# A change to a kernel

A Trainium2 kernel in raw Bass for eight cores. Each change is traced through the code before it is run; then its result is given, and at the end why.

## The inputs

From the reference program:

~~~python
kernel_name = 'mk_sandwich_d1_jaxref_1024_9f6f2f'
~~~

The reference program's inputs, by name, type and shape, before any split over the cores:

~~~text
L0_attn_x: float32 [8, 2048, 1024]
L0_attn_ln1_w: float32 [1024]
L0_attn_ln1_b: float32 [1024]
L0_attn_Wqk: float32 [256, 1024]
L0_attn_bqk: float32 [256]
L0_attn_Wv: float32 [2048, 1024]
L0_attn_bv: float32 [2048]
L0_attn_Wg: float32 [2048, 1024]
L0_attn_bg: float32 [2048]
L0_attn_Wo: float32 [1024, 2048]
L0_attn_bo: float32 [1024]
L0_attn_ln2_w: float32 [1024]
L0_attn_ln2_b: float32 [1024]
L0_attn_gamma: float32 [4, 256]
L0_attn_beta: float32 [4, 256]
L0_attn_pos_emb: float32 [65]
L0_ffn_W_fc: float32 [4096, 1024]
L0_ffn_b_fc: float32 [4096]
L0_ffn_A_fc: float32 [16, 1024]
L0_ffn_B_fc: float32 [4096, 16]
L0_ffn_W_proj: float32 [1024, 4096]
L0_ffn_b_proj: float32 [1024]
L0_ffn_A_proj: float32 [16, 4096]
L0_ffn_B_proj: float32 [1024, 16]
~~~

## The kernel

This version passes the check below. Parts that the changes do not touch are left out, as marked.

~~~python
import math
import numpy as np
import concourse.bass as bass
import concourse.mybir as mybir
from concourse.bass_utils import run_bass_kernel_spmd
F32 = mybir.dt.float32
BF16 = mybir.dt.bfloat16
I32 = mybir.dt.int32
AX = mybir.AxisListType.X
AF = mybir.ActivationFunctionType
OP = mybir.AluOpType
NCORES = 8
T = 2048
D = 1024
DQK = 256
E = 2048
FF = 4096
G = 64
NT = T // 128
ND = D // 128
NF = FF // 128
EPS = 1e-5
PI = math.pi
INV2PI = 1.0 / (2.0 * PI)
PI_LO = float(np.nextafter(np.float32(np.pi), np.float32(0.0)))
LORA_SCALING = 2.0
MAGIC = float(1.5 * 2 ** 23)
RSQRT_BITS = float(0x5f3759df)
PORD = list(range(16, 20)) + list(range(24, 32)) + list(range(16)) + \
    list(range(20, 24))
HEAD_ORDER = (3, 0, 2, 1)
def proj_after(o1):
    return o1 >= 4 and o1 % 3 != 0
NP1 = sum(proj_after(o) for o in range(NF))
class Count:
    def __init__(self):
        self.n = 0
    def up(self):
        self.n += 1
        return 1
def build_nc():
    nc = bass.Bass("TRN2", target_bir_lowering=False)
    dr = lambda name, shape, dt, kind: nc.dram_tensor(name, shape, dt, kind=kind).ap()
    x_h = dr("x", [T, D], F32, "ExternalInput")
    wqk_h = dr("wqk", [128, 8 * DQK], F32, "ExternalInput")
    wv_h = dr("wv", [4, 128, 8 * 512], F32, "ExternalInput")
# ... lines 47 to 61 left out
    scr_q = nc.dram_tensor("scr_q", [2, 128], F32, kind="Internal").ap()
    x2_scr = nc.dram_tensor("scr_x2", [T, D], BF16, kind="Internal").ap()
    KB = 1024
    RU = 16512
    RW = RU + 64 * KB
    RY = RW + 64 * KB
    RX = RY + 32 * KB
    RS = RX + 16 * KB
    RC = RS + 16 * KB
    def at(name, cols, dt, offset):
        return nc.alloc_sbuf_tensor_at(name, [128, cols], dt, offset=offset)
    U = at("U", 32768, BF16, RU)
    H = at("H", 32768, BF16, RU)
    TAB = at("TAB", 32768, BF16, RU)
    ZX = at("ZX", 32768, BF16, RU)
    ANG = at("ANG", 16384, F32, RU)
    TABv = TAB[:, :].rearrange("p (k s c) -> p k s c", k=4, s=16)
    ANGv = ANG[:, :].rearrange("p (k s c) -> p k s c", k=4, s=8)
    TURN = ANGv[:, :, 2, :]
    RND = ANGv[:, :, 3, :]
    M1 = TABv[:, 0:2, 15, :]
    M2 = TABv[:, 2:4, 15, :]
    def u_at(k, ei):
        return U[:, (k * 16 + ei) * 512:(k * 16 + ei + 1) * 512]
    def zx_at(t):
        i = t % 8
        o = ((i // 2) * 16 + 11 + 2 * (i % 2)) * 512
        return ZX[:, o:o + 1024]
    V = at("V", 8192, BF16, RW)
    WA = at("WA", 4096, BF16, RW + 16 * KB)
    WC = at("WC", 4096, BF16, RW + 24 * KB)
    LKT = at("LKT", 4096, BF16, RW + 32 * KB)
    WB = at("WB", 4096, BF16, RW + 40 * KB)
    LQ = at("LQ", 4096, BF16, RW + 48 * KB)
    ATT = at("ATT", 2048, BF16, RW + 56 * KB)
    LINKV = at("LINKV", 1024, BF16, RW + 60 * KB)
    WQK = at("WQK", 2048, BF16, RW + 60 * KB)
    XB = at("XB", 3 * 1024, BF16, RW)
    ZT = at("ZT", 2 * 1024, BF16, RW + 6 * KB)
    OL = at("OL", 1024, BF16, RW + 10 * KB)
    Z2 = at("Z2", 2 * 1024, BF16, RW + 12 * KB)
    WF = WB
    WPJ = at("WPJ", 32 * 1024, BF16, RW)
    WPX = at("WPX", 4 * 1024, BF16, RX)
    WOX = at("WOX", 8 * 1024, BF16, RX)
    def wpj_at(f):
        if 20 <= f < 24:
            return WPX[:, (f - 20) * 1024:(f - 19) * 1024]
        return WPJ[:, f * 1024:(f + 1) * 1024]
    def wo_at(ei):
        if ei < 8:
            return WOX[:, ei * 1024:(ei + 1) * 1024]
        w = WC if ei < 12 else WA
        return w[:, (ei % 4) * 1024:(ei % 4 + 1) * 1024]
    Y = at("Y", 16384, BF16, RY)
    OUT = at("OUT", 2 * 1024, F32, RY)
    X2T = at("X2T", 2 * 1024, BF16, RY + 8 * KB)
    def y_at(h, c, lo, n):
        o = (h * 8 + c) * 1024 + lo
        return Y[:, o:o + n]
    QK = at("QK", 2 * 1024, BF16, RX)
    UB = at("UB", 2 * 1024, BF16, RX + 4 * KB)
    LKF = at("LKF", 1024, BF16, RX + 8 * KB)
    QQ = at("QQ", 1024, BF16, RX + 10 * KB)
    QKK = at("QKK", 1024, BF16, RX + 12 * KB)
    SQ = at("SQ", 256, F32, RX + 14 * KB)
    BPJ = at("BPJ", 1024, BF16, RX + 8 * KB)
    APJ = at("APJ", 1024, BF16, RX + 10 * KB)
    BPJF = at("BPJF", 1024, F32, RX + 12 * KB)
    STG = at("STG", 4 * 1024, F32, RS)
    def stg_at(n):
        return STG[:, (n % 4) * 1024:(n % 4 + 1) * 1024]
    pos = [RC]
    def const(name, cols, dt):
        size = cols * (4 if dt == F32 else 2)
        t = at(name, cols, dt, pos[0])
        pos[0] += (size + 31) // 32 * 32
        return t
# ... lines 140 to 142 left out
    BRW = const("BRW", 1024, BF16)
    BFCT = const("BFCT", 2048, BF16)
    AFC = const("AFC", 256, BF16)
    IDON = const("IDON", 256, BF16)
    IDENT = IDON[:, 0:128]
    ONES = IDON[:, 128:256]
    COLS = const("COLS", 146, F32)
    LN1W = COLS[:, 0:8]
    LN1B = COLS[:, 8:16]
    GAMT = COLS[:, 16:24]
    BETT = COLS[:, 24:32]
    BQK = COLS[:, 32:34]
    BGC = COLS[:, 34:50]
    BFCC = COLS[:, 50:82]
    BIAS64 = COLS[:, 82:146]
    PIDX = const("PIDX", 1, F32)
    FREQ = const("FREQ", 1, F32)
    HPI = const("HPI", 1, F32)
    EPSC = const("EPSC", 1, F32)
    NHALF = const("NHALF", 4, F32)
    E16 = const("E16", 1, F32)
    NE16 = const("NE16", 1, F32)
    PSC = const("PSC", 1, F32)
    ST6 = const("ST6", 4 * 12, F32)
    MV = const("MV", 2 * 8, F32)
    VR = const("VR", 2 * 4, F32)
    RV = const("RV", 2 * 4, F32)
    LA = const("LA", 2 * 4, F32)
    LB = const("LB", 2 * 4, F32)
    NM = const("NM", 2 * 4, F32)
    RY0 = const("RY0", 2 * 4, F32)
    RT = const("RT", 2 * 4, F32)
    RYI = RY0.bitcast(I32)
    VRI = VR.bitcast(I32)
    MXP = const("MXP", 64, F32)
    MXC = const("MXC", 2, F32)
    QS = const("QS", 8, F32)
    QS2 = const("QS2", 8, F32)
    FSC = at("FSC", 2 * 128, F32, RC + 4 * KB)
    T2P = at("T2P", 1024, BF16, RC)
    PP = [nc.alloc_psum_tensor("PP%d" % i, [128, 1024], F32) for i in range(4)]
    def bank(b):
        return PP[b // 2][:, (b % 2) * 512:(b % 2 + 1) * 512]
    sm = nc.alloc_semaphore
# ... lines 187 to 192 left out
    stg_s = [sm("staged%d" % i) for i in range(4)]
    wqk_s = sm("ld_wqk")
    wv_s = [sm("ld_wv%d" % i) for i in range(4)]
# ... lines 196 to 200 left out
    x2l_s = [sm("x2_tile0"), sm("x2_tile1")]
    ot_s = [sm("out_stored0"), sm("out_stored1")]
    idx_s = sm("iotas")
    pv = sm("pool_step")
    rs_s = sm("rsqrt_done")
    ms_s = sm("memsets")
    yTmm_s = sm("yT_mm")
    qkmm_s = sm("qk_mm")
    vmm_s = sm("v_mm")
    gmm_s = sm("gate_mm")
# ... lines 211 to 223 left out
    yev_s = sm("yT_out")
    tab_s = sm("sincos")
    qkev_s = sm("qk_out")
    vev_s = sm("v_out")
    gev_s = sm("gate_out")
# ... lines 229 to 237 left out
    bpj_s = sm("bpj_scaled")
    ofin_s = sm("ffn_ln_out")
    dv = sm("dve_step")
    tabr_s = sm("angles")
    guess_s = sm("rsqrt_guess")
    lnv_s = sm("ln_var")
    lnb_s = sm("ln_coefs")
    zdone_s = sm("z_tile")
    rope_s = sm("rope_done")
    lkev_s = sm("lkT_out")
    att_s = sm("att_done")
# ... lines 249 to 256 left out
    with nc.Block() as block:
        @block.sync
        def _(sp):
            for n in range(NT):
                if n >= 4:
                    sp.wait_ge(zdone_s, n - 3)
                sp.dma_start(out=stg_at(n), in_=x_h[n * 128:(n + 1) * 128, :]
                             ).then_inc(stg_s[n % 4], 16)
            for i in range(64):
                if i < 4:
                    sp.wait_ge(zdone_s, 13 + i)
                else:
                    sp.wait_ge(mx_s, i - 3)
                src = wfc_h[i] if i < 32 else wpj_h[i - 32]
                sp.dma_start(out=stg_at(i), in_=src
                             ).then_inc(stg_s[i % 4], 16)
            def spread_max(r):
                sp.wait_ge(mxs_s, r + 1)
                sp.dma_start(out=scr_q[r:r + 1, :].rearrange("o p -> p o"),
                             in_=MXC[:, r:r + 1]).then_inc(qsc_s[r], 16)
                sp.wait_ge(qsc_s[r], 16)
                sp.dma_start(out=FSC[:, r * 128:(r + 1) * 128],
                             in_=scr_q[r:r + 1, :].broadcast_to([128, 128])
                             ).then_inc(qsc_s[r], 16)
            spread_max(0)
            for o1 in range(4):
                sp.wait_ge(mx_s, 61 + o1)
                sp.dma_start(out=stg_at(o1), in_=wfc_h[o1]
                             ).then_inc(stg_s[o1 % 4], 16)
            spread_max(1)
            order = [("f", o1) for o1 in range(4)]
            for o1 in range(4, NF):
                order.append(("f", o1))
                if proj_after(o1):
                    order.append(("p", sum(proj_after(o) for o in range(o1))))
            order += [("p", i) for i in range(NP1, NF)]
            order += [("f", NF + o1) for o1 in range(NF)]
            for n in range(4, len(order)):
                kind, i = order[n - 4]
                sp.wait_ge(q1_s if kind == "f" else q2_s, i + 1)
                kind, i = order[n]
                src = wfc_h[i % NF] if kind == "f" else wpj_h[PORD[i]]
                sp.dma_start(out=stg_at(n), in_=src
                             ).then_inc(stg_s[n % 4], 16)
        @block.gpsimd
        def _(g):
            k_pv = Count()
            def rsqrt(k):
                o = (k % 2) * 4
                y = RY0[:, o:o + 4]
                r = RT[:, o:o + 4]
                g.wait_ge(guess_s, k + 1)
                if k == 0:
                    g.wait_ge(ms_s, 4)
                g.tensor_tensor(out=RV[:, o:o + 4], in0=VR[:, o:o + 4], in1=NHALF[:, :], op=OP.pow).then_inc(rs_s, 1)
            g.iota(PIDX[:, :], [[1, 1]], channel_multiplier=1,
                   allow_small_or_imprecise_dtypes=True).then_inc(idx_s, 1)
            g.dma_start(out=WQK[:, :], in_=wqk_h).then_inc(wqk_s, 16)
            g.memset(HPI[:, :], PI_LO / 2).then_inc(ms_s, 1)
            g.memset(EPSC[:, :], EPS).then_inc(ms_s, 1)
            for r in range(4):
                g.dma_start(out=BRW[32 * r:32 * r + 1, :],
                            in_=bv_h[r // 2:r // 2 + 1, :]
                            ).then_inc(brw_s, 16)
            g.iota(RND, [[512, 4], [1, 512]], channel_multiplier=0,
                   allow_small_or_imprecise_dtypes=True).then_inc(idx_s, 1)
            g.memset(ATT[:, :], 0.0).then_inc(ms_s, 1)
            g.memset(NHALF[:, :], -0.5).then_inc(ms_s, 1)
            g.wait_ge(stg_s[2], 16)
            g.dma_start(out=WA[:, :], in_=wv_h[0]).then_inc(wv_s[0], 16)
            rsqrt(0)
            g.wait_ge(stg_s[2], 32)
            g.dma_start(out=WB[:, :], in_=wg_h[0]).then_inc(wg_s[0], 16)
            rsqrt(1)
            rsqrt(2)
            g.dma_start(out=WC[:, :], in_=wg_h[1]).then_inc(wg_s[1], 16)
            rsqrt(3)
            g.dma_start(out=LN2W[:, :], in_=ln2w_h).then_inc(ln2_s, 16)
            g.dma_start(out=LN2B[:, :], in_=ln2b_h).then_inc(ln2_s, 16)
            g.dma_start(out=AFC[:, :], in_=afc_h).then_inc(lor_s, 16)
            g.dma_start(out=BFCT[:, :], in_=bfct_h).then_inc(lor_s, 16)
            g.wait_ge(vmm_s, 16)
            g.dma_start(out=WA[:, :], in_=wv_h[1]).then_inc(wv_s[1], 16)
            g.wait_ge(gmm_s, 16)
            g.dma_start(out=WB[:, :], in_=wg_h[2]).then_inc(wg_s[2], 16)
            g.wait_ge(att_s, 4)
            g.dma_start(out=WOX[:, 0:4096], in_=wo_h[0]).then_inc(wo_s, 16)
            g.dma_start(out=WOX[:, 4096:8192], in_=wo_h[1]).then_inc(wo_s, 16)
            g.wait_ge(gmm_s, 32)
            g.dma_start(out=WC[:, :], in_=wv_h[2]).then_inc(wv_s[2], 16)
            g.wait_ge(vmm_s, 32)
            g.dma_start(out=WA[:, :], in_=wg_h[3]).then_inc(wg_s[3], 16)
# ... lines 349 to 391 left out
        def _(pe):
            def lk_transpose(r):
                pe.wait_ge(rope_s, 4 * r + 1)
                for c2 in range(2):
                    if r < 3:
                        pe.wait_ge(yev_s, 8 * r + 15 + c2)
                    elif c2 == 0:
                        pe.wait_ge(att_s, r)
                    else:
                        pe.wait_ge(lkev_s, 2 * r)
                    for tt in range(4):
                        m = pe.matmul(bank(6 + c2)[:, tt * 128:(tt + 1) * 128],
                                      LKF[:, c2 * 512 + tt * 128:
                                          c2 * 512 + (tt + 1) * 128],
                                      IDENT, start=True, stop=True)
                    m.then_inc(lktmm_s, 1)
            def scores(r):
                pe.wait_ge(rope_s, 4 * r + 3)
                pe.wait_ge(lkev_s, 2 * r + 1)
                for p in range(4):
                    for c2 in range(2):
                        m = pe.matmul(bank(6)[:, p * 128:(p + 1) * 128],
                                      QKK[:, c2 * 512 + p * 128:
                                          c2 * 512 + (p + 1) * 128],
                                      QQ[:, c2 * 512 + p * 128:
                                         c2 * 512 + (p + 1) * 128],
                                      start=c2 == 0, stop=c2 == 1)
                m.then_inc(scmm_s, 1)
            def v_chunk(gr, k):
                w = (WA, WA, WC, WB)[gr]
                if k == 0:
                    pe.wait_ge(wv_s[gr], 16)
                row = 64 * (gr // 2)
                col = (gr % 2) * 512
                for pr in range(2):
                    for q in range(2):
                        tt = 2 * pr + q
                        nv = 16 * gr + 4 * k + tt
                        if nv >= 4:
                            pe.wait_ge(vev_s, nv - 3)
                        if gr and k == 0 and tt < 2:
                            pe.wait_ge(lkvev_s, 2 * (gr - 1) + tt + 1)
                        rw = row + 32 * q
                        pe.matmul(bank(tt), ONES[rw:rw + 1, :],
                                  BRW[rw:rw + 1, col:col + 512],
                                  start=True, stop=False)
                    for q in range(2):
                        tt = 2 * pr + q
                        for c in range(ND):
                            m = pe.matmul(
                                bank(tt),
                                y_at(k // 2, c, (k % 2) * 512 + tt * 128, 128),
                                w[:, c * 512:(c + 1) * 512],
                                start=False, stop=c == ND - 1)
                        m.then_inc(vmm_s, 1)
            def gate_item(gr, k, e):
                w = (WB, WC, WB, WA)[gr]
                if k == 0 and e == 0:
                    pe.wait_ge(wg_s[gr], 16)
                ng = 16 * gr + 4 * k + e
                if gr == 0 and e < 2:
                    pe.wait_ge(qkev_s, 2 * k + e + 1)
                else:
                    pe.wait_ge(gev_s, ng - 1)
                for c in range(ND):
                    m = pe.matmul(
                        bank(4 + ng % 2),
                        w[:, c * 512 + e * 128:c * 512 + (e + 1) * 128],
                        y_at(k // 2, c, (k % 2) * 512, 512),
                        start=c == 0, stop=c == ND - 1)
                m.then_inc(gmm_s, 1)
            def gate_chunk(gr, k):
                for e in range(4):
                    gate_item(gr, k, e)
# ... lines 466 to 499 left out
                                      ATT[:, t * 128:(t + 1) * 128],
                                      start=False, stop=p == 3)
                    m.then_inc(pamm_s, 1)
            def y_transpose(k, c):
                if c >= 2:
                    pe.wait_ge(yev_s, 8 * k + c - 1)
                elif c == 0:
                    pe.wait_ge(zdone_s, 4 * k + 4)
                    if k >= 2:
                        pe.wait_ge(att_s, k - 1)
                elif k >= 2:
                    pe.wait_ge(lkev_s, 2 * k - 2)
                if k == 1 and c < 2:
                    pe.wait_ge(yev_s, 7 + c)
                for tt in range(4):
                    m = pe.matmul(
                        bank(6 + c % 2)[:, tt * 128:(tt + 1) * 128],
                        zx_at(4 * k + tt)[:, c * 128:(c + 1) * 128],
                        IDENT, start=True, stop=True)
                m.then_inc(yTmm_s, 1)
            def qk_chunk(k):
                pe.wait_ge(yev_s, 8 * k + 8)
                if k == 0:
                    pe.wait_ge(wqk_s, 16)
                for qc in range(2):
                    if k:
                        pe.wait_ge(gev_s, 4 * (k - 1) + 3 + qc)
                    for c in range(ND):
                        m = pe.matmul(bank(4 + qc),
                                      WQK[:, c * 256 + qc * 128:
                                          c * 256 + (qc + 1) * 128],
                                      y_at(k // 2, c, (k % 2) * 512, 512),
                                      start=c == 0, stop=c == ND - 1)
                    m.then_inc(qkmm_s, 1)
            pe.wait_ge(ld_s, 32)
            pe.wait_ge(ms_s, 3)
            for c in range(ND):
                y_transpose(0, c)
            for k in range(4):
                if k:
                    lk_transpose(k - 1)
# ... lines 541 to 543 left out
                else:
                    pe.wait_ge(brw_s, 64)
                v_chunk(0, k)
                for e in range(4):
                    gate_item(0, k, e)
                    if k < 3:
                        for c in (((), (0, 1), (2, 3, 4), (5, 6, 7))[e]):
                            y_transpose(k + 1, c)
            lk_transpose(3)
            gate_chunk(1, 0)
            scores(3)
            gate_chunk(1, 1)
            gate_chunk(1, 2)
            gate_chunk(1, 3)
            for gr in range(4):
# ... lines 559 to 720 left out
        def _(a):
# ... lines 722 to 730 left out
            def head(r, j):
                hidx = HEAD_ORDER[j]
                n = 4 * r + j
                if n >= 2:
                    a.wait_ge(rope_s, n - 1)
                if j == 0:
                    a.wait_ge(qkev_s, 2 * r + 2)
                for c2 in range(2):
                    q = (r % 2) * 1024 + c2 * 512
                    o = (n % 2) * 1024 + c2 * 512
                    a.activation(out=UB[:, o:o + 512], in_=QK[:, q:q + 512],
                                 func=ident,
                                 bias=BETT[:, 4 * c2 + hidx:4 * c2 + hidx + 1],
                                 scale=GAMT[:, 4 * c2 + hidx:
                                            4 * c2 + hidx + 1]
                                 ).then_inc(ub_s, 1)
            def v_out(gr, k):
                for tt in range(4):
                    n = 16 * gr + 4 * k + tt
                    a.wait_ge(vmm_s, n + 1)
                    t = 4 * k + tt
                    a.activation(out=V[:, t * 512:(t + 1) * 512],
                                 in_=bank(tt), func=AF.Silu
                                 ).then_inc(vev_s, 1)
            def gate_out(gr, k, e0, e1):
                for e in range(e0, e1):
                    n = 16 * gr + 4 * k + e
                    a.wait_ge(gmm_s, n + 1)
                    ei = 4 * gr + e
                    a.activation(out=u_at(k, ei), in_=bank(4 + n % 2),
                                 func=AF.Silu, bias=BGC[:, ei:ei + 1]
                                 ).then_inc(gev_s, 1)
            def y_out(k, c):
                a.wait_ge(yTmm_s, 8 * k + c + 1)
                a.activation(out=y_at(k // 2, c, (k % 2) * 512, 512),
                             in_=bank(6 + c % 2), func=ident,
                             bias=LN1B[:, c:c + 1], scale=LN1W[:, c:c + 1]
                             ).then_inc(yev_s, 1)
            def qk_out(k):
                for qc in range(2):
                    a.wait_ge(qkmm_s, 2 * k + qc + 1)
                    q = (k % 2) * 1024 + qc * 512
                    a.activation(out=QK[:, q:q + 512], in_=bank(4 + qc),
                                 func=AF.Silu, bias=BQK[:, qc:qc + 1]
                                 ).then_inc(qkev_s, 1)
            for c in range(ND):
                y_out(0, c)
            a.wait_ge(tabr_s, 1)
            a.wait_ge(ms_s, 2)
            a.activation(out=TABv[:, :, 9, :], in_=TURN, func=AF.Sin,
                         scale=2 * PI_LO).then_inc(tab_s, 1)
            a.wait_ge(tabr_s, 2)
            for sl in (8, 10):
                a.activation(out=TABv[:, :, sl, :], in_=RND, func=AF.Sin,
                             bias=HPI[:, :], scale=-2 * PI_LO
                             ).then_inc(tab_s, 1)
            for k in range(4):
                qk_out(k)
                head(k, 0)
                head(k, 1)
                v_out(0, k)
                if k < 3:
                    gate_out(0, k, 0, 2)
                    y_out(k + 1, 0)
                    head(k, 2)
                    y_out(k + 1, 1)
                    gate_out(0, k, 2, 3)
                    for c in (2, 3, 4):
                        y_out(k + 1, c)
                    gate_out(0, k, 3, 4)
                    for c in (5, 6, 7):
                        y_out(k + 1, c)
                    head(k, 3)
                else:
                    gate_out(0, k, 0, 4)
                    head(k, 2)
                    gate_out(1, 0, 0, 2)
                    head(k, 3)
                    gate_out(1, 0, 2, 4)
            gate_out(1, 1, 0, 4)
            gate_out(1, 2, 0, 4)
            gate_out(1, 3, 0, 4)
            for gr in range(4):
# ... lines 814 to 874 left out
            def lora1_out(h):
                a.wait_ge(t1mm_s, h + 1)
                a.activation(out=T1[:, :], in_=PP[3][:, :], func=ident,
                             scale=QS[:, 5:6]).then_inc(t1ev_s, 1)
# ... lines 879 to 931 left out
        def _(v):
# ... lines 933 to 935 left out
            def stats(lo, hi, st, mv):
                v.bn_stats(out=ST6[:, st * 12:st * 12 + 6], in_=lo
                           ).then_inc(dv, k_dv.up())
                v.bn_stats(out=ST6[:, st * 12 + 6:st * 12 + 12], in_=hi
                           ).then_inc(dv, k_dv.up())
                v.wait_ge(dv, k_dv.n)
                v.bn_aggr(out=mv, in_=ST6[:, st * 12:st * 12 + 12]
                          ).then_inc(dv, k_dv.up())
            def stage_wait():
                n = staged[0]
                staged[0] += 1
                v.wait_ge(stg_s[n % 4], 16 * (n // 4 + 1))
                return stg_at(n)
            def x_stats(k):
                par = k % 2
                mv3 = MV[:, par * 8:par * 8 + 8].rearrange(
                    "p (t s) -> p t s", s=2)
                for tt in range(4):
                    x = stage_wait()
                    stats(x[:, 0:512], x[:, 512:1024], tt, mv3[:, tt, :])
                o = par * 4
                v.wait_ge(dv, k_dv.n)
                v.tensor_scalar(out=VR[:, o:o + 4], in0=mv3[:, :, 1],
                                scalar1=1.0 + EPS, scalar2=EPS * EPS,
                                op0=OP.mult, op1=OP.add
                                ).then_inc(dv, k_dv.up())
                v.wait_ge(dv, k_dv.n)
                v.tensor_scalar(out=RYI[:, o:o + 4], in0=VRI[:, o:o + 4],
                                scalar1=-0.5, scalar2=RSQRT_BITS, op0=OP.mult,
                                op1=OP.add).then_inc(guess_s, 1)
            def x_norm(k):
                par = k % 2
                o = par * 4
                v.wait_ge(rs_s, k + 1)
                if k >= 2:
                    v.wait_ge(yTmm_s, 8 * (k - 1))
                for tt in range(4):
                    m = MV[:, par * 8 + 2 * tt:par * 8 + 2 * tt + 1]
                    v.tensor_scalar(out=zx_at(4 * k + tt),
                                    in0=stg_at(4 * k + tt), scalar1=m,
                                    scalar2=RV[:, o + tt:o + tt + 1],
                                    op0=OP.subtract, op1=OP.mult
                                    ).then_inc(zdone_s, 1)
            def tables():
                v.wait_ge(idx_s, 2)
                v.wait_ge(freq_s, 1)
                v.tensor_scalar(out=TURN, in0=RND, scalar1=FREQ[:, 0:1],
                                scalar2=INV2PI, op0=OP.mult, op1=OP.mult
                                ).then_inc(dv, k_dv.up())
                v.wait_ge(dv, k_dv.n)
                v.tensor_scalar(out=RND, in0=TURN, scalar1=MAGIC,
                                scalar2=MAGIC, op0=OP.add, op1=OP.subtract
                                ).then_inc(dv, k_dv.up())
                v.wait_ge(dv, k_dv.n)
                v.tensor_tensor(out=TURN, in0=TURN, in1=RND, op=OP.subtract
                                ).then_inc(tabr_s, 1)
                v.wait_ge(tabr_s, 1)
                v.scalar_tensor_tensor(out=RND, in0=TURN, scalar=0.25,
                                       in1=TURN, op0=OP.is_ge,
                                       op1=OP.subtract).then_inc(tabr_s, 1)
            def rope(r, j, d0, d1):
                n = 4 * r + j
                ub = UB[:, (n % 2) * 1024:(n % 2 + 1) * 1024].rearrange(
                    "p (c k) -> p c k", c=2)
                v.wait_ge(ub_s, 2 * n + 2)
                v.wait_ge(rope_s, n)
                v.tensor_mul(out=M1, in0=ub, in1=TABv[:, r, 8:10, :]
                             ).then_inc(dv, k_dv.up())
                v.tensor_mul(out=M2, in0=ub, in1=TABv[:, r, 9:11, :]
                             ).then_inc(dv, k_dv.up())
                v.wait_ge(dv, k_dv.n)
                v.tensor_sub(out=d0, in0=M1[:, 0, :], in1=M1[:, 1, :]
                             ).then_inc(dv, k_dv.up())
                v.tensor_add(out=d1, in0=M2[:, 0, :], in1=M2[:, 1, :]
                             ).then_inc(rope_s, 1)
# ... lines 1011 to 1013 left out
            def rotate(r, j):
                if r == 0 and j == 0:
                    v.wait_ge(tab_s, 3)
                if j == 0:
                    if r:
                        v.wait_ge(lktmm_s, 2 * r)
                    rope(r, 0, LKF[:, 0:512], LKF[:, 512:1024])
                elif j == 1:
                    if r:
                        v.wait_ge(scmm_s, r)
                    rope(r, 1, QQ[:, 0:512], QQ[:, 512:1024])
                elif j == 2:
                    rope(r, 2, QKK[:, 0:512], QKK[:, 512:1024])
                else:
                    rope(r, 3, LQ[:, r * 512:(r + 1) * 512],
                         LQ[:, T + r * 512:T + (r + 1) * 512])
            def lk_out(r):
                for c2 in range(2):
                    v.wait_ge(lktmm_s, 2 * r + c2 + 1)
                    v.tensor_copy(
                        out=LKT3[:, 4 * r:4 * r + 4, c2 * 128:(c2 + 1) * 128],
                        in_=bank(6 + c2).rearrange("p (t k) -> p t k", t=4)
                    ).then_inc(lkev_s, 1)
            def attention(r):
                v.wait_ge(scmm_s, r + 1)
                at3 = ATT[:, r * 512:(r + 1) * 512].rearrange(
                    "p (c k) -> p c k", c=4)
                for hf in range(2):
                    q = slice(64 * hf, 64 * hf + 64)
                    b3 = COLS[q, 82:146].unsqueeze(1).broadcast_to([64, 4, 64])
                    v.scalar_tensor_tensor(
                        out=sq3[q, :, :], in0=pc3[q, :, 64 * hf:64 * hf + 64],
                        scalar=1.0 / G, in1=b3, op0=OP.mult, op1=OP.add
                    ).then_inc(dv, k_dv.up())
                v.wait_ge(dv, k_dv.n)
                v.scalar_tensor_tensor(
                    out=at3[0:64, :, 0:64], in0=sq3[0:64, :, :], scalar=0.0,
                    in1=sq3[0:64, :, :], op0=OP.max, op1=OP.mult
                ).then_inc(dv, k_dv.up())
                v.scalar_tensor_tensor(
                    out=at3[64:128, :, 64:128], in0=sq3[64:128, :, :],
                    scalar=0.0, in1=sq3[64:128, :, :], op0=OP.max,
                    op1=OP.mult).then_inc(att_s, 1)
# ... lines 1057 to 1071 left out
            def gated(gr, k):
                for e in range(4):
                    n = 16 * gr + 4 * k + e
                    u = u_at(k, 4 * gr + e)
                    v.wait_ge(pamm_s, n + 1)
                    v.wait_ge(gev_s, n + 1)
                    v.tensor_tensor(out=u, in0=bank(6 + n % 2), in1=u,
                                    op=OP.mult).then_inc(gt_s, 1)
            def scales(r, qsl):
                v.wait_ge(qsc_s[r], 32)
                v.tensor_reduce(out=qsl[:, 0:1],
                                in_=FSC[:, r * 128:(r + 1) * 128], axis=AX,
                                op=OP.max).then_inc(dv, k_dv.up())
                v.wait_ge(dv, k_dv.n)
                v.reciprocal(out=qsl[:, 1:2], in_=qsl[:, 0:1]
                             ).then_inc(dv, k_dv.up())
                v.tensor_single_scalar(out=qsl[:, 3:4], in_=qsl[:, 0:1],
                                       scalar=1.0 / 127.0, op=OP.mult
                                       ).then_inc(dv, k_dv.up())
                v.wait_ge(dv, k_dv.n)
                v.tensor_single_scalar(out=qsl[:, 2:3], in_=qsl[:, 1:2],
                                       scalar=127.0, op=OP.mult
                                       ).then_inc(dv, k_dv.up())
                v.tensor_tensor(out=qsl[:, 4:5], in0=qsl[:, 3:4],
                                in1=qsl[:, 3:4], op=OP.mult
                                ).then_inc(dv, k_dv.up())
                v.wait_ge(dv, k_dv.n)
                v.tensor_single_scalar(out=qsl[:, 5:6], in_=qsl[:, 2:3],
                                       scalar=LORA_SCALING, op=OP.mult
                                       ).then_inc(qs_s, 1)
                v.wait_ge(qs_s, r + 1)
# ... lines 1103 to 1110 left out
            def quant_fc(n):
                if n >= 4:
                    v.wait_ge(fmm_s, n - 3)
                quantise(QS, WF[:, (n % 4) * 1024:(n % 4 + 1) * 1024], q1_s)
# ... lines 1115 to 1187 left out
            def final_add(t):
                ou = OUT[:, (t % 2) * 1024:(t % 2 + 1) * 1024]
                v.wait_ge(ofin_s, t + 1)
                v.wait_ge(x2l_s[t % 2], 16 * (t // 2 + 1))
                v.tensor_add(out=ou, in0=ou,
                             in1=X2T[:, (t % 2) * 1024:(t % 2 + 1) * 1024]
                             ).then_inc(out_s, 1)
            x_stats(0)
            x_norm(0)
            v.wait_ge(ld_s, 32)
            v.wait_ge(ms_s, 3)
            tables()
            v.tensor_single_scalar(out=E16[:, :], in_=PIDX[:, :], scalar=16.0,
                                   op=OP.is_equal).then_inc(dv, k_dv.up())
            v.wait_ge(dv, k_dv.n)
            v.tensor_scalar(out=NE16[:, :], in0=E16[:, :], scalar1=-1.0,
                            scalar2=1.0, op0=OP.mult, op1=OP.add
                            ).then_inc(dv, k_dv.up())
            for k in range(4):
                if k:
                    lk_out(k - 1)
                if k < 3:
                    x_stats(k + 1)
                if k:
                    attention(k - 1)
                rotate(k, 0)
                if k < 3:
                    x_norm(k + 1)
                for j in range(1, 4):
                    rotate(k, j)
            lk_out(3)
            attention(3)
# ... lines 1220 to 1267 left out
    def by_group(w):
        wt = np.asarray(w).T.reshape(8, 128, 4, 512)
        return ct(wt.transpose(2, 1, 0, 3).reshape(4, 128, 4096))
# ... lines 1271 to 1325 left out
~~~

## The check

Each version is built for the chip and then run in the instruction-level simulator with its race detector on. The run must end, and the outputs must be finite and agree with the reference within bounds. A version can fail by a data race, a semaphore race, a deadlock, NaN or inf, wrong values, a read of memory that it has not written, or a refusal by the build. The simulator fills memory that was never written with NaN and refuses most reads of bytes that still belong to an earlier tile.

## Change 1, to the kernel above

~~~diff
--- before.py
+++ after.py
@@ -5,7 +5,6 @@
 from concourse.bass_utils import run_bass_kernel_spmd
 F32 = mybir.dt.float32
 BF16 = mybir.dt.bfloat16
-I32 = mybir.dt.int32
 AX = mybir.AxisListType.X
 AF = mybir.ActivationFunctionType
 OP = mybir.AluOpType
@@ -25,13 +24,25 @@
 PI_LO = float(np.nextafter(np.float32(np.pi), np.float32(0.0)))
 LORA_SCALING = 2.0
 MAGIC = float(1.5 * 2 ** 23)
-RSQRT_BITS = float(0x5f3759df)
 PORD = list(range(16, 20)) + list(range(24, 32)) + list(range(16)) + \
     list(range(20, 24))
 HEAD_ORDER = (3, 0, 2, 1)
 def proj_after(o1):
     return o1 >= 4 and o1 % 3 != 0
 NP1 = sum(proj_after(o) for o in range(NF))
+GATE_ORDER = [(g, k, e)
+              for g, k in ((0, 0), (0, 1), (1, 0), (0, 2), (1, 1), (0, 3),
+                           (1, 2), (1, 3), (2, 0), (2, 1), (2, 2), (2, 3),
+                           (3, 0), (3, 1), (3, 2), (3, 3))
+              for e in range(4)]
+GATE_AT = {it: n for n, it in enumerate(GATE_ORDER)}
+def gates_beside(k):
+    if k == 0:
+        return []
+    return [(0, k - 1, e) for e in range(4)] + \
+        ([(1, k - 2, e) for e in range(4)] if k > 1 else [])
+def y_count(k, c):
+    return c // 2 + 1 if k == 0 else 8 * k - 4 + c + 1
 class Count:
     def __init__(self):
         self.n = 0
@@ -159,7 +170,6 @@
     FREQ = const("FREQ", 1, F32)
     HPI = const("HPI", 1, F32)
     EPSC = const("EPSC", 1, F32)
-    NHALF = const("NHALF", 4, F32)
     E16 = const("E16", 1, F32)
     NE16 = const("NE16", 1, F32)
     PSC = const("PSC", 1, F32)
@@ -170,10 +180,7 @@
     LA = const("LA", 2 * 4, F32)
     LB = const("LB", 2 * 4, F32)
     NM = const("NM", 2 * 4, F32)
-    RY0 = const("RY0", 2 * 4, F32)
-    RT = const("RT", 2 * 4, F32)
-    RYI = RY0.bitcast(I32)
-    VRI = VR.bitcast(I32)
+    NHALF = const("NHALF", 4, F32)
     MXP = const("MXP", 64, F32)
     MXC = const("MXC", 2, F32)
     QS = const("QS", 8, F32)
@@ -201,7 +208,7 @@
     x2l_s = [sm("x2_tile0"), sm("x2_tile1")]
     ot_s = [sm("out_stored0"), sm("out_stored1")]
     idx_s = sm("iotas")
-    pv = sm("pool_step")
+    turn_s = sm("turns")
     rs_s = sm("rsqrt_done")
     ms_s = sm("memsets")
     yTmm_s = sm("yT_mm")
@@ -238,8 +245,10 @@
     bpj_s = sm("bpj_scaled")
     ofin_s = sm("ffn_ln_out")
     dv = sm("dve_step")
-    tabr_s = sm("angles")
-    guess_s = sm("rsqrt_guess")
+    ang_s = sm("angles")
+    cosa_s = sm("cos_angles")
+    xvar_s = sm("x_var")
+    yd_s = sm("yT_out_vec")
     lnv_s = sm("ln_var")
     lnb_s = sm("ln_coefs")
     zdone_s = sm("z_tile")
@@ -300,44 +309,45 @@
                              ).then_inc(stg_s[n % 4], 16)
         @block.gpsimd
         def _(g):
-            k_pv = Count()
-            def rsqrt(k):
-                o = (k % 2) * 4
-                y = RY0[:, o:o + 4]
-                r = RT[:, o:o + 4]
-                g.wait_ge(guess_s, k + 1)
-                if k == 0:
-                    g.wait_ge(ms_s, 4)
-                g.tensor_tensor(out=RV[:, o:o + 4], in0=VR[:, o:o + 4], in1=NHALF[:, :], op=OP.pow).then_inc(rs_s, 1)
+            def rstd(n, lo, hi):
+                g.wait_ge(xvar_s, n + 1)
+                g.tensor_tensor(out=RV[:, lo:hi], in0=VR[:, lo:hi],
+                                in1=NHALF[:, 0:hi - lo], op=OP.pow
+                                ).then_inc(rs_s, 1)
             g.iota(PIDX[:, :], [[1, 1]], channel_multiplier=1,
                    allow_small_or_imprecise_dtypes=True).then_inc(idx_s, 1)
-            g.dma_start(out=WQK[:, :], in_=wqk_h).then_inc(wqk_s, 16)
+            g.iota(RND, [[512, 4], [1, 512]], channel_multiplier=0,
+                   allow_small_or_imprecise_dtypes=True).then_inc(idx_s, 1)
             g.memset(HPI[:, :], PI_LO / 2).then_inc(ms_s, 1)
             g.memset(EPSC[:, :], EPS).then_inc(ms_s, 1)
+            g.memset(NHALF[:, :], -0.5).then_inc(ms_s, 1)
+            g.wait_ge(ang_s, 2)
+            g.tensor_tensor(out=TURN, in0=TURN, in1=RND, op=OP.subtract
+                            ).then_inc(turn_s, 1)
+            g.wait_ge(ms_s, 3)
+            rstd(0, 0, 2)
+            g.wait_ge(stg_s[2], 16)
+            g.dma_start(out=WQK[:, :], in_=wqk_h).then_inc(wqk_s, 16)
+            g.dma_start(out=WA[:, :], in_=wv_h[0]).then_inc(wv_s[0], 16)
+            rstd(1, 2, 4)
             for r in range(4):
                 g.dma_start(out=BRW[32 * r:32 * r + 1, :],
                             in_=bv_h[r // 2:r // 2 + 1, :]
                             ).then_inc(brw_s, 16)
-            g.iota(RND, [[512, 4], [1, 512]], channel_multiplier=0,
-                   allow_small_or_imprecise_dtypes=True).then_inc(idx_s, 1)
             g.memset(ATT[:, :], 0.0).then_inc(ms_s, 1)
-            g.memset(NHALF[:, :], -0.5).then_inc(ms_s, 1)
-            g.wait_ge(stg_s[2], 16)
-            g.dma_start(out=WA[:, :], in_=wv_h[0]).then_inc(wv_s[0], 16)
-            rsqrt(0)
             g.wait_ge(stg_s[2], 32)
             g.dma_start(out=WB[:, :], in_=wg_h[0]).then_inc(wg_s[0], 16)
-            rsqrt(1)
-            rsqrt(2)
+            rstd(2, 4, 8)
+            rstd(3, 0, 4)
             g.dma_start(out=WC[:, :], in_=wg_h[1]).then_inc(wg_s[1], 16)
-            rsqrt(3)
+            rstd(4, 4, 8)
             g.dma_start(out=LN2W[:, :], in_=ln2w_h).then_inc(ln2_s, 16)
             g.dma_start(out=LN2B[:, :], in_=ln2b_h).then_inc(ln2_s, 16)
             g.dma_start(out=AFC[:, :], in_=afc_h).then_inc(lor_s, 16)
             g.dma_start(out=BFCT[:, :], in_=bfct_h).then_inc(lor_s, 16)
             g.wait_ge(vmm_s, 16)
             g.dma_start(out=WA[:, :], in_=wv_h[1]).then_inc(wv_s[1], 16)
-            g.wait_ge(gmm_s, 16)
+            g.wait_ge(gmm_s, GATE_AT[0, 3, 3] + 1)
             g.dma_start(out=WB[:, :], in_=wg_h[2]).then_inc(wg_s[2], 16)
             g.wait_ge(att_s, 4)
             g.dma_start(out=WOX[:, 0:4096], in_=wo_h[0]).then_inc(wo_s, 16)
@@ -394,7 +404,7 @@
                 pe.wait_ge(rope_s, 4 * r + 1)
                 for c2 in range(2):
                     if r < 3:
-                        pe.wait_ge(yev_s, 8 * r + 15 + c2)
+                        pe.wait_ge(yev_s, y_count(r + 1, 6 + c2))
                     elif c2 == 0:
                         pe.wait_ge(att_s, r)
                     else:
@@ -448,9 +458,9 @@
                 w = (WB, WC, WB, WA)[gr]
                 if k == 0 and e == 0:
                     pe.wait_ge(wg_s[gr], 16)
-                ng = 16 * gr + 4 * k + e
-                if gr == 0 and e < 2:
-                    pe.wait_ge(qkev_s, 2 * k + e + 1)
+                ng = GATE_AT[gr, k, e]
+                if ng in (0, 1, 4, 5, 12, 13):
+                    pe.wait_ge(qkev_s, {0: 4, 4: 6, 12: 8}[ng - e] - 1 + e)
                 else:
                     pe.wait_ge(gev_s, ng - 1)
                 for c in range(ND):
@@ -500,30 +510,44 @@
                                       ATT[:, t * 128:(t + 1) * 128],
                                       start=False, stop=p == 3)
                     m.then_inc(pamm_s, 1)
+            def y_transpose0():
+                for tt in range(4):
+                    pe.wait_ge(zdone_s, tt + 1)
+                    for c in range(ND):
+                        m = pe.matmul(bank(c)[:, tt * 128:(tt + 1) * 128],
+                                      zx_at(tt)[:, c * 128:(c + 1) * 128],
+                                      IDENT, start=True, stop=True)
+                        if tt == 3:
+                            m.then_inc(yTmm_s, 1)
             def y_transpose(k, c):
-                if c >= 2:
-                    pe.wait_ge(yev_s, 8 * k + c - 1)
+                b = 4 + c % 4 if k == 1 else 6 + c % 2
+                if c == 0:
+                    pe.wait_ge(zdone_s, 4 * k + 4)
+                if k == 1:
+                    if c < 2:
+                        pe.wait_ge(qkev_s, c + 1)
+                    elif c >= 4:
+                        pe.wait_ge(yev_s, y_count(1, c - 4))
+                elif c >= 2:
+                    pe.wait_ge(yev_s, y_count(k, c - 2))
                 elif c == 0:
-                    pe.wait_ge(zdone_s, 4 * k + 4)
-                    if k >= 2:
-                        pe.wait_ge(att_s, k - 1)
-                elif k >= 2:
+                    pe.wait_ge(att_s, k - 1)
+                else:
                     pe.wait_ge(lkev_s, 2 * k - 2)
-                if k == 1 and c < 2:
-                    pe.wait_ge(yev_s, 7 + c)
                 for tt in range(4):
                     m = pe.matmul(
-                        bank(6 + c % 2)[:, tt * 128:(tt + 1) * 128],
+                        bank(b)[:, tt * 128:(tt + 1) * 128],
                         zx_at(4 * k + tt)[:, c * 128:(c + 1) * 128],
                         IDENT, start=True, stop=True)
                 m.then_inc(yTmm_s, 1)
             def qk_chunk(k):
-                pe.wait_ge(yev_s, 8 * k + 8)
+                pe.wait_ge(yev_s, y_count(k, 7))
                 if k == 0:
+                    pe.wait_ge(yd_s, 4)
                     pe.wait_ge(wqk_s, 16)
                 for qc in range(2):
-                    if k:
-                        pe.wait_ge(gev_s, 4 * (k - 1) + 3 + qc)
+                    if k >= 2:
+                        pe.wait_ge(gev_s, (3, 11)[k - 2] + qc)
                     for c in range(ND):
                         m = pe.matmul(bank(4 + qc),
                                       WQK[:, c * 256 + qc * 128:
@@ -532,9 +556,7 @@
                                       start=c == 0, stop=c == ND - 1)
                     m.then_inc(qkmm_s, 1)
             pe.wait_ge(ld_s, 32)
-            pe.wait_ge(ms_s, 3)
-            for c in range(ND):
-                y_transpose(0, c)
+            y_transpose0()
             for k in range(4):
                 if k:
                     lk_transpose(k - 1)
@@ -544,15 +566,19 @@
                 else:
                     pe.wait_ge(brw_s, 64)
                 v_chunk(0, k)
-                for e in range(4):
-                    gate_item(0, k, e)
+                items = gates_beside(k)
+                for n, it in enumerate(items):
+                    gate_item(*it)
                     if k < 3:
-                        for c in (((), (0, 1), (2, 3, 4), (5, 6, 7))[e]):
+                        for c in range(n * 8 // len(items),
+                                       (n + 1) * 8 // len(items)):
                             y_transpose(k + 1, c)
+                if k == 0:
+                    for c in range(ND):
+                        y_transpose(1, c)
             lk_transpose(3)
-            gate_chunk(1, 0)
+            gate_chunk(0, 3)
             scores(3)
-            gate_chunk(1, 1)
             gate_chunk(1, 2)
             gate_chunk(1, 3)
             for gr in range(4):
@@ -754,7 +780,7 @@
                                  ).then_inc(vev_s, 1)
             def gate_out(gr, k, e0, e1):
                 for e in range(e0, e1):
-                    n = 16 * gr + 4 * k + e
+                    n = GATE_AT[gr, k, e]
                     a.wait_ge(gmm_s, n + 1)
                     ei = 4 * gr + e
                     a.activation(out=u_at(k, ei), in_=bank(4 + n % 2),
@@ -762,8 +788,9 @@
                                  ).then_inc(gev_s, 1)
             def y_out(k, c):
                 a.wait_ge(yTmm_s, 8 * k + c + 1)
+                b = c if k == 0 else 4 + c % 4 if k == 1 else 6 + c % 2
                 a.activation(out=y_at(k // 2, c, (k % 2) * 512, 512),
-                             in_=bank(6 + c % 2), func=ident,
+                             in_=bank(b), func=ident,
                              bias=LN1B[:, c:c + 1], scale=LN1W[:, c:c + 1]
                              ).then_inc(yev_s, 1)
             def qk_out(k):
@@ -773,13 +800,13 @@
                     a.activation(out=QK[:, q:q + 512], in_=bank(4 + qc),
                                  func=AF.Silu, bias=BQK[:, qc:qc + 1]
                                  ).then_inc(qkev_s, 1)
-            for c in range(ND):
-                y_out(0, c)
-            a.wait_ge(tabr_s, 1)
-            a.wait_ge(ms_s, 2)
+            a.wait_ge(turn_s, 1)
             a.activation(out=TABv[:, :, 9, :], in_=TURN, func=AF.Sin,
                          scale=2 * PI_LO).then_inc(tab_s, 1)
-            a.wait_ge(tabr_s, 2)
+            for c in range(0, ND, 2):
+                y_out(0, c)
+            a.wait_ge(ms_s, 1)
+            a.wait_ge(cosa_s, 1)
             for sl in (8, 10):
                 a.activation(out=TABv[:, :, sl, :], in_=RND, func=AF.Sin,
                              bias=HPI[:, :], scale=-2 * PI_LO
@@ -789,25 +816,21 @@
                 head(k, 0)
                 head(k, 1)
                 v_out(0, k)
-                if k < 3:
-                    gate_out(0, k, 0, 2)
-                    y_out(k + 1, 0)
-                    head(k, 2)
-                    y_out(k + 1, 1)
-                    gate_out(0, k, 2, 3)
-                    for c in (2, 3, 4):
-                        y_out(k + 1, c)
-                    gate_out(0, k, 3, 4)
-                    for c in (5, 6, 7):
-                        y_out(k + 1, c)
-                    head(k, 3)
-                else:
-                    gate_out(0, k, 0, 4)
-                    head(k, 2)
-                    gate_out(1, 0, 0, 2)
-                    head(k, 3)
-                    gate_out(1, 0, 2, 4)
-            gate_out(1, 1, 0, 4)
+                if k == 0:
+                    head(0, 2)
+                    for c in range(ND):
+                        y_out(1, c)
+                    head(0, 3)
+                items = gates_beside(k)
+                for n, (gr, kk, e) in enumerate(items):
+                    gate_out(gr, kk, e, e + 1)
+                    if n in (1, 3):
+                        head(k, 2 + n // 2)
+                    if k < 3:
+                        for c in range(n * 8 // len(items),
+                                       (n + 1) * 8 // len(items)):
+                            y_out(k + 1, c)
+            gate_out(0, 3, 0, 4)
             gate_out(1, 2, 0, 4)
             gate_out(1, 3, 0, 4)
             for gr in range(4):
@@ -946,53 +969,56 @@
                 staged[0] += 1
                 v.wait_ge(stg_s[n % 4], 16 * (n // 4 + 1))
                 return stg_at(n)
-            def x_stats(k):
+            def x_stats(k, t0, t1, n):
                 par = k % 2
                 mv3 = MV[:, par * 8:par * 8 + 8].rearrange(
                     "p (t s) -> p t s", s=2)
-                for tt in range(4):
+                for tt in range(t0, t1):
                     x = stage_wait()
                     stats(x[:, 0:512], x[:, 512:1024], tt, mv3[:, tt, :])
-                o = par * 4
-                v.wait_ge(dv, k_dv.n)
-                v.tensor_scalar(out=VR[:, o:o + 4], in0=mv3[:, :, 1],
-                                scalar1=1.0 + EPS, scalar2=EPS * EPS,
-                                op0=OP.mult, op1=OP.add
-                                ).then_inc(dv, k_dv.up())
-                v.wait_ge(dv, k_dv.n)
-                v.tensor_scalar(out=RYI[:, o:o + 4], in0=VRI[:, o:o + 4],
-                                scalar1=-0.5, scalar2=RSQRT_BITS, op0=OP.mult,
-                                op1=OP.add).then_inc(guess_s, 1)
-            def x_norm(k):
+                if n is not None:
+                    o = par * 4
+                    lo = 0 if k else t0
+                    v.wait_ge(dv, k_dv.n)
+                    v.tensor_scalar(out=VR[:, o + lo:o + t1],
+                                    in0=mv3[:, lo:t1, 1],
+                                    scalar1=1.0 + EPS, scalar2=EPS * EPS,
+                                    op0=OP.mult, op1=OP.add
+                                    ).then_inc(xvar_s, 1)
+            def x_norm(k, t0, t1, n):
                 par = k % 2
                 o = par * 4
-                v.wait_ge(rs_s, k + 1)
-                if k >= 2:
+                v.wait_ge(rs_s, n + 1)
+                if k >= 2 and t0 == 0:
                     v.wait_ge(yTmm_s, 8 * (k - 1))
-                for tt in range(4):
+                for tt in range(t0, t1):
                     m = MV[:, par * 8 + 2 * tt:par * 8 + 2 * tt + 1]
                     v.tensor_scalar(out=zx_at(4 * k + tt),
                                     in0=stg_at(4 * k + tt), scalar1=m,
                                     scalar2=RV[:, o + tt:o + tt + 1],
                                     op0=OP.subtract, op1=OP.mult
                                     ).then_inc(zdone_s, 1)
-            def tables():
+            def y_out0(c):
+                v.wait_ge(yTmm_s, c + 1)
+                v.tensor_scalar(out=y_at(0, c, 0, 512), in0=bank(c),
+                                scalar1=LN1W[:, c:c + 1],
+                                scalar2=LN1B[:, c:c + 1],
+                                op0=OP.mult, op1=OP.add).then_inc(yd_s, 1)
+            def angles():
                 v.wait_ge(idx_s, 2)
                 v.wait_ge(freq_s, 1)
                 v.tensor_scalar(out=TURN, in0=RND, scalar1=FREQ[:, 0:1],
                                 scalar2=INV2PI, op0=OP.mult, op1=OP.mult
-                                ).then_inc(dv, k_dv.up())
-                v.wait_ge(dv, k_dv.n)
+                                ).then_inc(ang_s, 1)
+                v.wait_ge(ang_s, 1)
                 v.tensor_scalar(out=RND, in0=TURN, scalar1=MAGIC,
                                 scalar2=MAGIC, op0=OP.add, op1=OP.subtract
-                                ).then_inc(dv, k_dv.up())
-                v.wait_ge(dv, k_dv.n)
-                v.tensor_tensor(out=TURN, in0=TURN, in1=RND, op=OP.subtract
-                                ).then_inc(tabr_s, 1)
-                v.wait_ge(tabr_s, 1)
+                                ).then_inc(ang_s, 1)
+            def cos_angles():
+                v.wait_ge(turn_s, 1)
                 v.scalar_tensor_tensor(out=RND, in0=TURN, scalar=0.25,
                                        in1=TURN, op0=OP.is_ge,
-                                       op1=OP.subtract).then_inc(tabr_s, 1)
+                                       op1=OP.subtract).then_inc(cosa_s, 1)
             def rope(r, j, d0, d1):
                 n = 4 * r + j
                 ub = UB[:, (n % 2) * 1024:(n % 2 + 1) * 1024].rearrange(
@@ -1074,7 +1100,7 @@
                     n = 16 * gr + 4 * k + e
                     u = u_at(k, 4 * gr + e)
                     v.wait_ge(pamm_s, n + 1)
-                    v.wait_ge(gev_s, n + 1)
+                    v.wait_ge(gev_s, GATE_AT[gr, k, e] + 1)
                     v.tensor_tensor(out=u, in0=bank(6 + n % 2), in1=u,
                                     op=OP.mult).then_inc(gt_s, 1)
             def scales(r, qsl):
@@ -1192,28 +1218,38 @@
                 v.tensor_add(out=ou, in0=ou,
                              in1=X2T[:, (t % 2) * 1024:(t % 2 + 1) * 1024]
                              ).then_inc(out_s, 1)
-            x_stats(0)
-            x_norm(0)
+            angles()
+            x_stats(0, 0, 2, 0)
+            x_stats(0, 2, 3, None)
+            x_norm(0, 0, 2, 0)
+            x_stats(0, 3, 4, 1)
+            x_norm(0, 2, 4, 1)
             v.wait_ge(ld_s, 32)
-            v.wait_ge(ms_s, 3)
-            tables()
+            for c in range(1, ND, 2):
+                y_out0(c)
+            cos_angles()
             v.tensor_single_scalar(out=E16[:, :], in_=PIDX[:, :], scalar=16.0,
                                    op=OP.is_equal).then_inc(dv, k_dv.up())
             v.wait_ge(dv, k_dv.n)
             v.tensor_scalar(out=NE16[:, :], in0=E16[:, :], scalar1=-1.0,
                             scalar2=1.0, op0=OP.mult, op1=OP.add
                             ).then_inc(dv, k_dv.up())
-            for k in range(4):
-                if k:
-                    lk_out(k - 1)
+            v.wait_ge(ms_s, 4)
+            x_stats(1, 0, 2, None)
+            rotate(0, 0)
+            x_stats(1, 2, 4, 2)
+            rotate(0, 1)
+            x_norm(1, 0, 4, 2)
+            rotate(0, 2)
+            rotate(0, 3)
+            for k in range(1, 4):
+                lk_out(k - 1)
                 if k < 3:
-                    x_stats(k + 1)
-                if k:
-                    attention(k - 1)
-                rotate(k, 0)
+                    x_stats(k + 1, 0, 4, k + 2)
+                attention(k - 1)
                 if k < 3:
-                    x_norm(k + 1)
-                for j in range(1, 4):
+                    x_norm(k + 1, 0, 4, k + 2)
+                for j in range(4):
                     rotate(k, j)
             lk_out(3)
             attention(3)
~~~

### Trace

**Step 1. The diff in order.**
- Constants: `I32`, `RSQRT_BITS`, `RY0`, `RT`, `RYI` and `VRI` go, and `NHALF` moves. `GATE_ORDER`, `GATE_AT`, `gates_beside` and `y_count` arrive.
- Semaphores: `pv`, `tabr_s` and `guess_s` go. `turn_s`, `ang_s`, `cosa_s`, `xvar_s` and `yd_s` arrive.
- GpSimd: `rstd(n, lo, hi)` replaces `rsqrt(k)`. The subtract into `TURN` moves here, and the memsets and DMAs are reordered.
- PE: `y_transpose0` uses banks 0-7 and `y_transpose(1, c)` banks 4-7. The gate order, `lk_transpose` and `qk_chunk` waits follow new counts.
- ACT: even `y_out(0, c)`, a new gate order, and `ms_s` waited to 1.
- DVE: `x_stats(k, t0, t1, n)`, `x_norm(k, t0, t1, n)`, `y_out0` on odd banks, `angles`, `cos_angles` and a new main order. It touches `VR`, `RV`, `MV`, `ST6`, `TURN`, `RND`.

**Step 2. Removed names.** `RYI` and `VRI` were used only in the old `x_stats`, and `y`, `r` only in the old `rsqrt`. `k_pv` and `tabr_s` have no printed reader left. `NHALF` has 4 columns, and `NHALF[:, 0:hi - lo]` takes at most 4. Its memset is third, and `g.wait_ge(ms_s, 3)` precedes `rstd(0, 0, 2)`. Closed.

**Step 3. Angles.** `angles()` waits `idx_s` 2 and `freq_s` 1, writes `TURN` (`ang_s` 1), waits, and writes `RND` (`ang_s` 2). GpSimd waits `ang_s` 2 and writes `TURN`, all in SBUF in fp32, which is legal there. ACT and DVE both wait `turn_s` 1 before reading. `cos_angles` overwrites `RND` after `turn_s`, so GpSimd's read is over. ACT reads `RND` after `cosa_s` 1. `FREQ`'s writer is left out. Could the lower ACT wait leave `EPSC` open? `y_out(0, 0)` waits `yTmm_s`, PE waited `zdone_s`, DVE waited `rs_s`, and GpSimd passed `ms_s` 3 first. That chain covers `HPI` and `EPSC`.

**Step 4. Are all columns of `VR` written before `rstd` reads them?** The writer is `out=VR[:, o + lo:o + t1]` with `lo = 0 if k else t0`.
- `x_stats(0, 0, 2, 0)`: o=0, lo=0, t1=2. It writes `VR[:, 0:2]`, `xvar_s` 1. `rstd(0, 0, 2)` reads 0:2, which matches.
- `x_stats(0, 2, 3, None)`: fills `MV` for tile 2 only, because `if n is not None` skips the variance line.
- `x_stats(0, 3, 4, 1)`: k=0, t0=3, so lo=3 and t1=4. It writes `VR[:, 3:4]`, `xvar_s` 2.
- `rstd(1, 2, 4)`: waits `xvar_s` 2 and reads `in0=VR[:, 2:4]`.

Column 2 has had no write. Does any other call supply it? `x_stats(1, 0, 2, None)` writes no `VR`, and `x_stats(1, 2, 4, 2)` has o=4, lo=0, t1=4, so it writes 4:8. Column 2 is first written by `x_stats(2, 0, 4, 3)`, which is much later: it follows `lk_out(0)`, and PE reaches the matching transposes only after `zdone_s` 4 and more.

Could an alias have placed data there? `T2P` and `FSC` lie over the constant area, but `FSC` is loaded only in `spread_max`, after the maxima. `T2P` belongs to the later LoRA part, whose writer is left out. The printed early instructions write only their own constants. So the GpSimd `pow` reads four never-written bytes on each partition, on every schedule.

**Step 5. What follows from it.** `RV[:, 2]` becomes pow(NaN, -0.5), which is NaN. `x_norm(0, 2, 4, 1)` uses `scalar2=RV[:, 2:3]` for tile 2, so `zx_at(2)` is NaN, and `y_transpose0` sends it through the PE into columns 256:384 of all eight banks. Nothing masks it.

**Step 6. Does anything fail earlier?** Before `rstd(1, ...)`, DVE has run `angles`, stats on tiles 0-3 and `x_norm(0, 0, 2, 0)`. The last waits `rs_s` 1 and writes slots 11-14 of row 0. `TURN` and `RND` are bf16 slots 4-7, so they are disjoint. The mean of tile 2 is covered by `v.wait_ge(dv, k_dv.n)` in the following call. No unordered pair appears.

**Step 7. PSUM of the first chunk.** PE writes 128-column pieces with `start=True`; the Trainium skill's PSUM page says such a start clears bits over the bank and keeps data, and nothing accumulates here. Bank c is signalled at tt=3 as `yTmm_s` c+1. ACT reads the even banks (`yev_s` 4), DVE the odd ones (`yd_s` 4). `qk_chunk(0)` waits `y_count(0, 7)` = 4 and `yd_s` 4 before banks 4 and 5 are reused, and `v_chunk(0, 0)` follows for banks 0-3.

**Step 8. Chunk 1 transposes.** c=0 and 1 take banks 4 and 5 after `qkev_s` 1 and 2. c=2 and 3 take banks 6 and 7, free since step 7. c=4 waits `y_count(1, 0)` = 5 and c=7 waits 8, each the reader of the same bank. `lk_transpose(0)` waits 11 and 12, again the readers of banks 6 and 7. Chunk 2, c=0 waits `att_s` 1 for bank 6, and c=1 waits `lkev_s` 2 for bank 7.

**Step 9. Gate numbering.** At k=1, numbers 0 and 1 wait `qkev_s` 3 and 4. At k=2, 4 and 5 wait 5 and 6; at k=3, 12 and 13 wait 7 and 8. `qk_chunk(2)` waits `gev_s` 3 and 4, `qk_chunk(3)` 11 and 12, the last users of banks 4 and 5. The reload of WB waits 23+1 = 24, after `(0, 3, 3)`. PE and ACT run 0-3, 4-11, 12-19, 20-23, 24-31 in the same order. `u_at(0, 4)` overwrites `TURN` only at k=2, on ACT after its sines, and after DVE's `cosa_s`.

**Step 10. Progress.** The reordered queues: x tile 6 needs `zdone_s` 3, which needs `rs_s` 2 from `rstd(1, ...)`, ahead of the `stg_s[2]` 32 wait. `x_norm(1, 0, 4, 2)` follows `rotate(0, 1)`, which needs `ub_s` 4 from `head(0, 1)`, ahead of ACT's `y_out(1, 0)`. `head(0, 2)` needs `rope_s` 1. No cycle is seen.

**Step 11. Weighing.** The only fault found is certain on every schedule: `rstd(1, 2, 4)` reads `VR[:, 2:3]`, which `lo = 0 if k else t0` leaves unwritten when t0 is 3. The unwritten read comes first and NaN is its result, so the forecast is a read of never-written memory, with a NaN report as the close alternative.

Verdict before the run: it reads memory that it has not written, or goes out of bounds (chance of passing: 3 in 100).

### Result

The version read memory that it had not written, or went out of bounds.

~~~text
RuntimeError: Attempt to read data for sbuf tensor VR_94 (id: 57) accessed memory that's partially uninitialized
~~~

## Trying a fix

Step 4 found this fault: VR_94 is VR, and the unwritten part is column 2, read by rstd(1, 2, 4). The write numbered 1 must cover VR[:, 2:4]. Mending lo keeps the split statistics; MV for tile 2 is already ready there.

~~~diff
--- before.py
+++ after.py
@@ -979,5 +979,5 @@
                 if n is not None:
                     o = par * 4
-                    lo = 0 if k else t0
+                    lo = 2 if n == 1 else 0
                     v.wait_ge(dv, k_dv.n)
                     v.tensor_scalar(out=VR[:, o + lo:o + t1],
~~~

The call x_stats(0, 3, 4, 1) now writes VR[:, 2:4] before xvar_s reaches 2; the other calls keep lo at 0. Its dv wait covers both aggregates in MV, and columns 0:2 are untouched. No count or space changes. The remaining risk is a second fault in the reordered gates, banks or queues that the early stop hid, including one against left-out lines; the printed waits appear to close those, so a pass is likely. Chance of passing: 88 in 100.

The patched version passed the check.

The pass confirms that `VR[:, 2:4]` is now written before `rstd(1, 2, 4)` reads it, and that nothing else stops the check; the patched version was not run on a chip. It cures the fault and gives up no overlap or part of the change. "must cover" is too strong: the call `x_stats(0, 2, 3, None)` could have written column 2 itself, without raising `xvar_s`.

## Why change 1 failed

The rule is that every column a consumer reads needs a write ordered before the read; a count shows that a call ran, not what it covered. The fault shows in two ranges in the code: the write `VR[:, o + lo:o + t1]` and the read `in0=VR[:, lo:hi]`.

A chip would be harmed (not run): `RV[:, 2:3]` would come from leftover SBUF contents, and `x_norm` would scale tile 2 by it. Before the change, one write of all four columns, `out=VR[:, o:o + 4]`, protected the read.

The trace in hindsight. The forecast was right, and step 4 decided it.

Recounted and agreeing: `y_count(1, 0)` = 5, `y_count(1, 6)` = 11, `GATE_AT[0, 3, 3] + 1` = 24, `qk_chunk(3)` waits 11 and 12, and tile 6 waits `zdone_s` 3.

Step 5's NaN path was not run, since the simulator stopped at the read. Steps 3 and 4 leave `FREQ`'s writer and `T2P`'s writer to omitted lines. The patched version keeps the new waits and gate order examined in steps 7 to 10, so its pass supports those closings in the simulator only.

To carry over. When a batched computation is split into ranges and some calls only gather statistics, list the columns each call really writes, and compare the union of the writes ordered before each consumer's read with the range that it reads. A semaphore count such as `xvar_s` 2 shows that a call ran, not that it covered the skipped columns.
